# A change to a kernel

A Trainium2 kernel in raw Bass. Each change is traced through the code before it is run; then its result is given, and at the end why.

## The kernel

This version passes the check below. Parts that the changes do not touch are left out, as marked.

~~~python
from contextlib import ExitStack
import concourse.bass as bass
from concourse import mybir
ALU = mybir.AluOpType
ACT = mybir.ActivationFunctionType
AX = mybir.AxisListType.X
F8 = mybir.dt.float8e4
F32, BF16, F16 = mybir.dt.float32, mybir.dt.bfloat16, mybir.dt.float16
U8, I8, U32, I32 = mybir.dt.uint8, mybir.dt.int8, mybir.dt.uint32, mybir.dt.int32
P = 128
EPS = 1e-5
SLOPE = 0.2
SLOPE3 = 0.1
GQ, GD = 40.0, 10.0
KEYS = 8
# ... lines 16 to 22 left out
        self.name, self.H, self.D, self.KB = name, H, D, KB
        self.C = D + 1
# ... lines 25 to 27 left out
def build(nc, x, adj, W1, a1, W2, a2, Wself, bself, Wneigh, bneigh, gamma, beta, WC, aC, W3, B3, out):
    B, N, F = x.shape
    T = N // P
    LA = Layer("gat_heads", W1.shape[0], W1.shape[2], 1)
    LB = Layer("gat_out", 1, F, W1.shape[0] * W1.shape[2] // P)
    LC = Layer("gat_mid", 4, WC.shape[1] // 4, 1)
    HIDDEN = LA.H * LA.D
    KW = N + KEYS
# ... lines 36 to 39 left out
    LIST_LB, LIST_L3 = LA.H, T - 1
# ... lines 41 to 45 left out
    with ExitStack() as ctx:
# ... lines 47 to 52 left out
        X = sb("X", [P, T, F])
        Hn = sb("Hn", [P, T, F])
        X2 = sb("X2", [P, T, F])
        Hn2 = sb("Hn2", [P, T, F])
        Agg = sb("Agg", [P, T, F])
        best = sb("best", [P, KEYS, F])
        G = sb("G", [P, KEYS, F])
        idx = sb("idx", [P, 2, KEYS], U32)
        key = sb("key", [P, KW], F16)
        Zs = sb("Zs", [P, T * 2 * LA.C])[:, :]
        WHbuf = sb("WHbuf", [P, T * LA.H * LA.C])
        xcbuf = sb("xcbuf", [P, T * HIDDEN])
        Pbuf = sb("Pbuf", [P, 2, N])
        Rb = sb("Rb", [P, 2, N])
        hT = sb("hT", [P, 2, 2, P])
        iota = sb("iota", [P, N], F16)
        ident = sb("ident", [P, P])
# ... lines 70 to 72 left out
        before = sb("before", [T, T + 1])
# ... lines 74 to 80 left out
        for L in (LA, LB, LC):
            Wf[L] = dict(cat=sb(L.name + "_cat", [P, L.KB, L.H * L.D + 2 * L.H]),
                         f1=sb(L.name + "_f1", [P, L.KB, L.H]), f2=sb(L.name + "_f2", [P, L.KB, L.H]))
        Wsn = sb("Wsn", [P, 2, F])
        W3s = sb("W3s", [P, 2, F])
        rowsb = sb("rowsb", [P, 4, F])
        deg = sb("deg", [P, T])
        lone = sb("lone", [P, T])
# ... lines 89 to 91 left out
        small = sb("small", [P, 5, T])
        pooled = sb("pooled", [P, 2, F])
        count = sb("count", [P, 2, 1])
        stats = sb("stats", [P, T, 6])
# ... lines 96 to 113 left out
        xc = xcbuf[:, :].rearrange("p (t c) -> p t c", t=T)
# ... lines 115 to 118 left out
        Y = xcbuf[:, 0:T * F].rearrange("p (t f) -> p t f", t=T)
# ... lines 120 to 122 left out
        free_P = {LA: 2 * T, LB: 2, LC: 2 * T}
        marks = [half[:, k * (N // 4):(k + 1) * (N // 4)].bitcast(I32)
                 for half in (Hn2[:, :, :].rearrange("p t f -> p (t f)"), Pbuf[:, 0, :]) for k in range(4)]
# ... lines 126 to 132 stand in the diff
        x1 = nc.dram_tensor("x1", [B, P, T * F], F32, kind="Internal").ap()
        h1 = nc.dram_tensor("h1", [B, P, T * F], F32, kind="Internal").ap()
        bytes_A = nc.dram_tensor("bytes_A", [B * T, P, N], U8, kind="Internal").ap()
        bytes_AT = nc.dram_tensor("bytes_AT", [B * T, P, N], U8, kind="Internal").ap()
# ... lines 137 to 149 left out
        x1_in = sem("x1_in")
# ... lines 151 to 163 left out
        ln = [dict(root=sem(f"ln{k}_root"), st=sem(f"ln{k}_stats"), v=sem(f"ln{k}_chain"), h=sem(f"ln{k}_done")) for k in range(5)]
        S = {L: {k: sem(f"{L.name}_{k}") for k in (
# ... lines 166 to 195 left out
        maxima = sem("maxima")
        M = {m: {k: sem(f"{m}_{k}") for k in ("T", "hT", "W", "ev", "y")} for m in ("sage", "pool")}
        part = sem("part")
# ... lines 199 to 207 left out
        POST = {LA: 11, LB: 9, LC: 9}
        MINNED = {LA: 9, LB: 6}
        SPLITS, ROUNDED = 4, 3
        def plain(eng):
            eng.wait_ge(ready, 1)
        def settle(eng):
            eng.sem_inc(settled, 1)
        class Chain:
            def __init__(self, eng, s, start, total):
                self.eng, self.s, self.start, self.total, self.n = eng, s, start, total, 0
            def __call__(self, ins):
                self.n += 1
                ins.then_inc(self.s, 1)
                plain(self.eng)
# ... lines 222 to 242 stand in the diff
        def _(sp):
            loads = (
                (Wf[LA]["cat"][:, 0, 0:HIDDEN].rearrange("p (h d) -> p h d", h=LA.H), W1.rearrange("h f d -> f h d")),
                (Wf[LB]["cat"][:, :, 0:F], W2.rearrange("(k p) c -> p k c", p=P)),
# ... lines 247 to 281 left out
            def store_lists(b, t):
                lo = sp.value_load(cum[0:1, bass.ds(b * (T + 1) + t, 1)], min_val=0, max_val=ROUNDS)
                hi = sp.value_load(cum[0:1, bass.ds(b * (T + 1) + t + 1, 1)], min_val=0, max_val=ROUNDS)
                with sp.Fori(lo, hi) as r:
                    plain(sp)
                    sp.wait_ge(idx_ready, r + 1)
                    sp.dma_start(lists[bass.ds(r, 1)].rearrange("o p k -> (o p) k"), found_idx[:, :]).then_inc(list_in, 16)
# ... lines 289 to 292 left out
            def load(b, alone):
                with sp.Fori(0, T // 2) as tt:
                    for u in range(2):
                        rows = x[bass.ds(b, 1), bass.ds(tt * (2 * P) + u * P, P), :].rearrange("o p f -> (o p) f")
                        sp.dma_start(tile_of(X, tt * 2 + u), rows).then_inc(x_in, 16)
                        plain(sp)
# ... lines 299 to 305 stand in the diff
                exponentials(LA, 0, b)
                plain(sp)
                sp.wait_ge(cast_done, b * T + (T + 2))
# ... lines 309 to 329 left out
                sp.wait_ge(S[LA]["pe"], b * (LA.H * T) + LA.H * T + free_P[LA])
                sp.wait_ge(h0_out, b * 16 + 16)
                settle(sp)
# ... lines 333 to 345 stand in the diff
                sp.dma_start(table[1:N + 1, :].rearrange("(t p) f -> p t f", p=P), Hn[:, :, :]).then_inc(tab_in, 16)
                plain(sp)
                sp.wait_ge(tab_in, b * 16 + 16)
# ... lines 349 to 351 left out
            def restore(after, latest):
                plain(sp)
                sp.wait_ge(out_done, after * 16)
                sp.wait_ge(S[LA]["pe"], latest * (LA.H * T) + LA.H * T + free_P[LA])
# ... lines 356 to 364 stand in the diff
                for u in range(2):
                    head_rows(LC, 2, b, u, u)
                for pair in range(LC.H // 2):
                    for u in range(2):
                        if not alone:
                            head_lists((b + 1, *LIST_LC), pair, u)
                        if pair < LC.H // 2 - 1:
                            head_rows(LC, 2, b, pair * 2 + u + 2, u)
                plain(sp)
                sp.wait_ge(S[LC]["pe"], b * (LC.H * T) + LC.H * T + free_P[LC])
                settle(sp)
                with sp.Fori(0, T) as t:
                    sp.dma_start(tile_of(AT, t), of(bytes_A, b * T + t)).then_inc(A_in, 16)
            def last_layer(b, following, alone):
                if following is not None:
                    plain(sp)
                    sp.wait_ge(S[LC]["pe"], b * (LC.H * T) + LC.H * T + free_P[LC])
                    settle(sp)
                    load(following, False)
                plain(sp)
# ... lines 385 to 391 stand in the diff
            built = [0]
            def c(ins):
                built[0] += 1
                ins.then_inc(cchain, 1)
# ... lines 396 to 433 left out
            def tile(b, t, last):
# ... lines 435 to 441 left out
                with pool.Fori(lo + 1, hi) as r:
# ... lines 443 to 446 left out
                    for half in range(2):
# ... lines 448 to 452 left out
                        part = slice(half * KEYS // 2, (half + 1) * KEYS // 2)
# ... lines 454 to 484 left out
        def _(act):
            def norm(k, b, src, dst, func):
                plain(act)
                act.wait_ge(ln[k]["v"], b * LN_CHAIN + 5)
                act.activation(small[:, 4, :], small[:, 4, :], ACT.Sqrt, bias=eps[:, 0:1], scale=1.0 / F).then_inc(ln[k]["root"], 1)
                plain(act)
                act.wait_ge(ln[k]["v"], (b + 1) * LN_CHAIN)
                with act.Fori(0, T) as t:
                    act.activation(dst[:, bass.ds(t, 1), :], src[:, bass.ds(t, 1), :], func,
                                   bias=small[:, 1, bass.ds(t, 1)], scale=small[:, 0, bass.ds(t, 1)]).then_inc(ln[k]["h"], 1)
            def prepare(L, b):
                s = S[L]
                with act.Fori(0, T // 2) as tt:
# ... lines 498 to 504 left out
                    for u in range(2):
# ... lines 506 to 508 left out
                        for k, row in enumerate((f1row, f2row)):
                            act.activation(row[0:L.H, bass.ds(tt * (2 * P) + u * P, P)],
                                           ps[0:L.H, 4 + u, k * P:(k + 1) * P], ACT.Copy).then_inc(s["row"], 1)
# ... lines 512 to 523 left out
                act.wait_ge(s["hs"], b + 1)
                act.activation(hsum[:, 0:L.H * L.C], ps[:, 6, 0:L.H * L.C], ACT.Copy).then_inc(s["hsc"], 1)
            def elu_exp(L, n, h):
# ... lines 527 to 533 stand in the diff
                plain(act)
                act.wait_ge(s["sv"], m * SPLITS + k + 2)
                if k == 0:
                    act.wait_ge(s["pe"], m * T + T)
                v = V[L][u].rearrange("p t (g s c) -> p t g s c", g=2, s=3)[:, :, :, k, :]
                act.activation(v, Zs.rearrange("p (t g c) -> p t g c", t=T, g=2), ACT.Copy).then_inc(s["sa"], 1)
            def signs(L, b, h, u, following, ended):
# ... lines 541 to 544 left out
                for jb in range(T):
                    plain(act)
                    act.wait_ge(s["pe"], n * T + (jb + 1 + 2 * T - RING))
                    act.activation(marks[(u * T + jb) % RING].bitcast(I8), Rb[:, u, :], ACT.Sign,
                                   bias=q[:, jb, hs], scale=-1.0).then_inc(s["sg"], 1)
# ... lines 550 to 555 left out
            def heads(L, b):
# ... lines 557 to 560 left out
                with act.Fori(0, L.H // 2 - 1) as hh:
                    signs(L, b, hh * 2 + 1, 1, True, True)
                    signs(L, b, hh * 2 + 2, 0, True, True)
# ... lines 564 to 569 stand in the diff
                        cast(following, tt)
                    for u in range(2):
                        n = b * T + tt * 2 + u
                        plain(act)
                        act.wait_ge(M[m]["T"], n + 1)
                        act.wait_ge(M[m]["W"], n + 1)
                        act.activation(hT[:, u, :, :], ps[:, u, 0:2 * P].rearrange("p (k c) -> p k c", k=2),
                                       ACT.Copy).then_inc(M[m]["hT"], 1)
                    if results:
                        for u in range(2):
                            plain(act)
                            act.wait_ge(M[m]["W"], b * T + tt * 2 + (u + 3))
                            act.activation(Y[:, bass.ds(tt * 2 + u, 1), :],
                                           ps[:, 2 + u, 0:F].rearrange("p (o f) -> p o f", o=1), ACT.Copy).then_inc(M[m]["ev"], 1)
            def store_lists(b, t):
                lo = act.value_load(cum[0:1, bass.ds(b * (T + 1) + t, 1)], min_val=0, max_val=ROUNDS)
                hi = act.value_load(cum[0:1, bass.ds(b * (T + 1) + t + 1, 1)], min_val=0, max_val=ROUNDS)
                with act.Fori(lo, hi) as r:
                    plain(act)
                    act.wait_ge(idx_ready, r + 1)
                    act.dma_start(lists[bass.ds(r, 1)].rearrange("o p k -> (o p) k"), found_idx[:, :]).then_inc(list_in, 16)
            def cast(b, tt):
                for u in range(2):
# ... lines 593 to 596 left out
                    act.activation(stage_bf[:, u, :], stage_i32[:, u, :],
                                   ACT.Copy, accum_out=deg[:, bass.ds(tt * 2 + u, 1)]).then_inc(bf_done, 1)
                    act.activation(A[:, bass.ds(tt * 2 + u, 1), :], stage_i32[:, u, :].rearrange("p (o n) -> p o n", o=1),
                                   ACT.Copy, scale=float(ONE8)).then_inc(cast_done, 1)
# ... lines 601 to 607 stand in the diff
                act.wait_ge(lv, b * LV_CHAIN + LV_CHAIN)
                settle(act)
                plain(act)
                act.wait_ge(h0_out, b * 16 + 16)
                if not (alone or (isinstance(b, int) and b == 1)):
# ... lines 613 to 627 stand in the diff
                act.wait_ge(x1_out, (b + (1 if alone else 2)) * 32)
                settle(act)
                heads(LC, b)
            def last_layer(b, following, alone):
                norm(3, b, X2, Hn2, ACT.Relu)
                plain(act)
                act.wait_ge(ln[3]["h"], b * T + T)
                act.activation(PS3[:, :, 0:F], Hn2[:, :, :], ACT.Copy).then_inc(part, 1)
                for k in (1, 2):
                    plain(act)
                    act.wait_ge(rest_done, b * 2 + k)
                    act.activation(PS3[:, :, k * F:(k + 1) * F], rest, ACT.Copy).then_inc(part, 1)
                if not alone:
                    store_lists(b + 1, LIST_L3)
                plain(act)
                act.wait_ge(part, b * 3 + 3)
                operands("pool", b, True, following)
            act.sem_inc(cast_done, 2)
            for L in (LA, LB, LC):
                act.sem_inc(S[L]["hT"], 2)
                act.sem_inc(S[L]["row"], 4)
                act.sem_inc(S[L]["sg"], 2 * T)
            for m in ("sage", "pool"):
                act.sem_inc(M[m]["hT"], 2)
# ... lines 652 to 658 stand in the diff
                settle(dve)
# ... lines 660 to 665 stand in the diff
                mean_e, m2_e, mean_o, m2_o = (stats[:, :, i] for i in (1, 2, 4, 5))
                v(dve.tensor_tensor(small[:, 2, :], mean_e, mean_o, ALU.add))
                v(dve.tensor_tensor(small[:, 3, :], mean_e, mean_o, ALU.subtract))
# ... lines 669 to 679 stand in the diff
                with dve.Fori(0, T // 2) as tt:
                    for u in range(2):
                        n = b * T + tt * 2 + u
                        plain(dve)
                        dve.wait_ge(s["W"], n + 3)
                        dve.tensor_copy(wh[:, bass.ds(tt * 2 + u, 1), :, 0:L.D].rearrange("p o h d -> p (o h) d"),
                                        ps[:, 2 + u, 0:L.H * L.D].rearrange("p (h d) -> p h d", h=L.H)).then_inc(s["ev"], 1)
                        dve.tensor_copy(f2c[:, bass.ds(tt * 2 + u, 1), 0:2 * L.H].rearrange("p o h -> p (o h)"),
                                        ps[:, 2 + u, L.H * L.D:L.H * L.D + 2 * L.H]).then_inc(s["ev"], 1)
# ... lines 689 to 696 left out
                dve.wait_ge(s["ev"], (b + 1) * 2 * T + 4)
# ... lines 698 to 709 left out
                v(dve.tensor_tensor(wh, wh, d[:, :, 0:L.H].rearrange("p t (h o) -> p t h o", o=1).broadcast_to([P, T, L.H, L.C]),
                                    ALU.mult))
                v.end()
# ... lines 713 to 719 stand in the diff
                for jb in range(T):
                    plain(dve)
# ... lines 722 to 729 stand in the diff
                plain(dve)
                dve.wait_ge(s["sa"], m * ROUNDED + k)
                if k == 0:
                    hs = slice(h, h + 1) if isinstance(h, int) else bass.ds(h, 1)
                    w = WH(L)[:, :, hs, :].rearrange("p t o c -> p t (o c)")
                    dve.tensor_tensor(z[:, :, 0, :], w, q[:, :, hs].broadcast_to([P, T, C]), ALU.mult).then_inc(s["sv"], 1)
# ... lines 736 to 739 left out
            def mask(L, hn, u, between=()):
                s = S[L]
                for jb in range(T):
# ... lines 743 to 745 left out
                    dve.wait_ge(s["sg"], hn * T + (jb + 1 + 2 * T))
# ... lines 747 to 751 left out
            def finish_head(L, h, hn, lone):
                s, C, D = S[L], L.C, L.D
# ... lines 754 to 772 left out
                at = slice(h * D, (h + 1) * D) if isinstance(h, int) else bass.ds(h * D, D)
                if L is LC:
                    v(dve.tensor_tensor(X2[:, :, at], X2[:, :, at], o, ALU.add))
                else:
                    E = xc[:, :, at]
                    v(dve.tensor_scalar(E, o, 0.0, None, ALU.min))
                    plain(dve)
                    dve.wait_ge(s["e"], hn + 1)
                    v(dve.tensor_scalar(o, o, 0.0, -1.0, ALU.max, ALU.add))
                    v(dve.tensor_tensor(E, E, o, ALU.add))
                v.end()
            def finish(L, hn, lone):
# ... lines 785 to 791 stand in the diff
                plain(dve)
                dve.wait_ge(s["pe"], (hn + 1) * T + free_P[L])
                v(dve.tensor_tensor(zt, lone[:, :].rearrange("p (t o) -> p t o", o=1).broadcast_to([P, T, C]),
                                    hs.rearrange("p (o c) -> p o c", o=1).broadcast_to([P, T, C]), ALU.mult))
                full, w = T // L.per_bank, L.per_bank * C
                zf = Z[:, 0:full * w].rearrange("p (b c) -> p b c", b=full)
                v(dve.tensor_tensor(zf, zf, ps[:, 0:full, 0:w], ALU.add))
                v(dve.tensor_tensor(Z[:, full * w:], Z[:, full * w:], ps[:, full, 0:T * C - full * w], ALU.add))
                v(dve.reciprocal(rden[:, :], zt[:, :, L.D]))
                v(dve.tensor_tensor(o, o, rden[:, :].rearrange("p (t o) -> p t o", o=1).broadcast_to([P, T, L.D]), ALU.mult))
                v(dve.tensor_scalar(E, o, 0.0, None, ALU.min))
                plain(dve)
                dve.wait_ge(s["e"], hn + 1)
                v(dve.scalar_tensor_tensor(E, o, 0.0, E, ALU.max, ALU.add))
                plain(dve)
                dve.wait_ge(h0_in, hn * 16 + 16)
                v(dve.scalar_tensor_tensor(Hn[:, :, :], E, -1.0, Hn[:, :, :], ALU.add, ALU.add))
                v(dve.tensor_tensor(X[:, :, :], X[:, :, :], Hn[:, :, :], ALU.add))
                v.end()
            def heads(L, b, lone, lists=None):
                def head(h, pair, u, following, ended):
                    n = b * L.H + h
                    beside = []
# ... lines 815 to 832 left out
            def list_tiles(b, tiles, begin):
                parts = [part for t in tiles for part in list_tile(b, t)]
                return [(begin + k * (T - 1 - begin) // (len(parts) - 1), part) for k, part in enumerate(parts)]
            def list_tile(b, t):
                lo = []
                def number(t):
                    settle(dve)
                    return dve.value_load(cum[0:1, bass.ds(b * (T + 1) + t, 1)], min_val=0, max_val=ROUNDS)
                def keys():
                    v = Chain(dve, keyed, (b * T + t) * 3, 3)
                    v(dve.scalar_tensor_tensor(key[:, 0:N], A[:, bass.ds(t, 1), :].rearrange("p o n -> p (o n)"), 0.0, iota[:, :],
                                               ALU.is_gt, ALU.mult))
                    block_keys = key[:, bass.ds(t * P, P)]
                    v(dve.tensor_tensor(block_keys, block_keys, offdiag[:, :], ALU.mult))
                    v(dve.tensor_copy(key[:, N:N + 1], selfkey[:, bass.ds(t, 1)]))
                    v.end()
                    dve.sem_inc(removed, 1)
                def first_round():
                    lo.append(number(t))
                    greatest(lo[0])
                def other_rounds():
                    with dve.Fori(lo[0] + 1, number(t + 1)) as r:
                        dve.match_replace(key[:, :], keys8[:, :], key[:, :], 0.0).then_inc(removed, 1)
                        plain(dve)
                        dve.wait_ge(removed, r + 1)
                        greatest(r)
                return keys, first_round, other_rounds
# ... lines 860 to 877 left out
            for L, av in ((LA, Pbuf[:, 0, 0:2 * HIDDEN].rearrange("p (h e d) -> p h e d", h=LA.H, e=2)),
# ... lines 879 to 881 left out
                for k in range(L.KB):
                    for e, dst in ((0, w["f1"]), (1, w["f2"])):
                        wv = w["cat"][:, k, 0:L.H * L.D].rearrange("p (h d) -> p h d", h=L.H)
                        pv = prod[:, 0:L.H * L.D].rearrange("p (h d) -> p h d", h=L.H)
# ... lines 886 to 892 left out
                dve.sem_inc(S[L]["ev"], 4)
                dve.sem_inc(S[L]["pv"], 2 * POST[L])
# ... lines 895 to 898 left out
            dve.sem_inc(M["sage"]["ev"], 2)
# ... lines 900 to 902 left out
            def take(b, tt):
                for u in range(2):
# ... lines 905 to 907 left out
                    dve.tensor_scalar(AT[:, :, bass.ds(tt * (2 * P) + u * P, P)],
                                      psb[:, 3, :].rearrange("p (j i) -> p j i", j=T), float(NEG8), None,
                                      ALU.mult).then_inc(at_done, 1)
                    plain(dve)
                    dve.wait_ge(cast_done, n + 3)
                    dve.scalar_tensor_tensor(Dg[:, bass.ds(tt * 2 + u, 1), :].rearrange("p o c -> p (o c)"),
                                             A[:, bass.ds(tt * 2 + u, 1), bass.ds(tt * (2 * P) + u * P, P)].rearrange("p o c -> p (o c)"),
                                             0.0, identb[:, :], ALU.is_gt, ALU.mult).then_inc(dg_done, 1)
# ... lines 916 to 922 stand in the diff
                v = Chain(dve, lv, b * LV_CHAIN, LV_CHAIN)
                plain(dve)
                dve.wait_ge(dg_done, (b + 1) * T)
                v(dve.tensor_copy(lone_before[:, :], lone[:, :]))
                v(dve.tensor_reduce(aii[:, :], Dg, AX, ALU.add))
                v(dve.tensor_scalar(lone[:, :], deg[:, :], 0.0, None, ALU.is_equal))
                v(dve.tensor_tensor(aii[:, :], deg[:, :], aii[:, :], ALU.subtract))
                v(dve.scalar_tensor_tensor(selfkey[:, :], aii[:, :], 0.0, selfidx[:, :], ALU.is_equal, ALU.mult))
                plain(dve)
                dve.wait_ge(deg_ps, b + 1)
                v(dve.tensor_reduce(mdeg[:, 0:1], ps[0:T, 6, 0:P], AX, ALU.max))
                v(dve.tensor_scalar(mdegi[:, 0:1], mdeg[:, 0:1], float(KEYS - 1), None, ALU.add))
                v(dve.tensor_scalar(mdegi[:, 1:2], mdegi[:, 0:1], 3, None, ALU.arith_shift_right))
                v(dve.tensor_scalar(mdeg[:, 1:2], mdegi[:, 1:2], 2.0, None, ALU.max))
                prepare(LA, b)
                plain(dve)
                dve.wait_ge(cum_ps, b + 1)
                v(dve.tensor_scalar(cumf[:, :], ps[0:1, 5, 0:T + 1], base[:, 0:1], None, ALU.add))
                v(dve.tensor_copy(cum[:, bass.ds(b * (T + 1), T + 1)], cumf[:, :]))
                v(dve.tensor_copy(base[:, :], cumf[:, T:T + 1]))
                v.end()
                if not (alone or (isinstance(b, int) and b == 1)):
# ... lines 945 to 964 stand in the diff
                dve.wait_ge(ln[4]["h"], (b + 1) * T)
                for op, row in ((ALU.mult, 2), (ALU.add, 3)):
                    v(dve.tensor_tensor(Y, Y,
                                        rowsb[:, row:row + 1, :].broadcast_to([P, T, F]), op))
# ... lines 969 to 974 stand in the diff
                plain(dve)
                dve.wait_ge(x1_out, (b + (1 if alone else 2)) * 32)
                if alone:
                    heads(LC, b, lone)
                else:
                    heads(LC, b, lone_before, (b + 1, *LIST_LC))
            def last_layer(b, following, alone):
                statistics(3, b, X2)
                dve.memset(PS3[:, :, 3 * F:SP3], 1.0).then_inc(ones3, 1)
                plain(dve)
                dve.wait_ge(part, b * 3 + 1)
                dve.tensor_tensor(rest, Hn2[:, :, :], PS3[:, :, 0:F], ALU.subtract).then_inc(rest_done, 1)
                plain(dve)
                dve.wait_ge(part, b * 3 + 2)
                dve.tensor_tensor(rest, rest, PS3[:, :, F:2 * F], ALU.subtract).then_inc(rest_done, 1)
# ... lines 990 to 992 left out
                with dve.Fori(0, T // 2) as tt:
# ... lines 994 to 1003 left out
                    if following is not None:
                        take(following, tt)
                v = Chain(dve, M["pool"]["y"], b, 1)
                plain(dve)
# ... lines 1008 to 1022 stand in the diff
                        plain(pe)
                        if arrived:
                            pe.wait_ge(arrived, n + 1)
                        pe.wait_ge(s["hT"], n + 1)
                        for k in range(L.KB):
                            ins = pe.transpose(ps[:, u, k * P:(k + 1) * P],
                                               source[:, tt * 2 + u, k * P:(k + 1) * P],
                                               ident[:, :])
                        ins.then_inc(s["T"], 1)
                    for u in range(2):
                        n = b * T + tt * 2 + u
                        plain(pe)
                        pe.wait_ge(s["hT"], n + 3)
                        pe.wait_ge(s["ev"], n * 2 + 2)
# ... lines 1037 to 1039 left out
                        for e, wf in enumerate((w["f1"], w["f2"])):
                            for k in range(L.KB):
                                ins = pe.matmul(ps[0:L.H, 4 + u, e * P:(e + 1) * P], wf[:, k, :], hT[:, u, k, :],
                                                start=k == 0, stop=k == L.KB - 1)
                        ins.then_inc(s["W"], 1)
                plain(pe)
                pe.wait_ge(s["v"], b * PREP_CHAIN[L] + 2)
                pe.matmul(ps[:, 7, 0:L.H], ones[0:L.H, :], cdiag[0:L.H, 0:L.H], start=True, stop=True).then_inc(s["cb"], 1)
# ... lines 1048 to 1055 stand in the diff
                    rhs = WHbuf[:, jb * L.H * L.C:jb * L.H * L.C + L.width]
                    for i in range(T):
                        c0 = i % L.per_bank * L.width
# ... lines 1059 to 1064 stand in the diff
                pe.wait_ge(s["sa"], (hn + 1) * ROUNDED)
                for jb in range(T):
                    k = u * T + jb
# ... lines 1068 to 1070 left out
                    pe.wait_ge(s["p"], hn * T + (jb + 1))
                    settle(pe)
                    for i in range(T):
                        if jb == 0 and i % (T // 2) == 0:
                            plain(pe)
                            pe.wait_ge(s["pv"], (hn + 1) * POST[L] + (1 + i // (T // 2)))
                            settle(pe)
                        at = slice(i * P, (i + 1) * P)
                        both = ps[:, i // 2, i % 2 * 256:i % 2 * 256 + 256].rearrange("p (g x) -> p g x", g=2)
                        first = jb == 0 and i % 2 == 0
                        pe.matmul(both[:, :, 0:G], greater[:, at], v.rearrange("p (g x) -> p g x", g=2),
                                  start=first, stop=False, skip_group_check=True)
                        ins = pe.matmul(both[:, 0, 0:G], A8[:, jb, at], v[:, 0:G], start=False, stop=jb == T - 1, skip_group_check=True)
# ... lines 1084 to 1091 left out
            def square(m, b, weights, following=None):
                s = M[m]
                for tt in range(T // 2):
                    if m == "pool":
                        for u in range(2):
# ... lines 1097 to 1100 left out
                            for k in range(T):
                                ins = pe.matmul(ps[:, 4 + u, 0:3 * F + 1],
# ... lines 1103 to 1118 left out
                    for u in range(2):
# ... lines 1120 to 1123 left out
                        for k in range(2):
                            ins = pe.matmul(ps[:, 2 + u, 0:F], hT[:, u, k, :], weights[:, k, :], start=k == 0, stop=k == 1)
                        ins.then_inc(s["W"], 1)
            pe.sem_inc(at_ps, 2)
            for L in (LA, LB, LC):
                pe.sem_inc(S[L]["W"], 2)
                pe.sem_inc(S[L]["pe"], free_P[L])
            for m in ("sage", "pool"):
                pe.sem_inc(M[m]["W"], 2)
            pe.wait_ge(ready, 1)
            def transposed(b, tt, u):
# ... lines 1135 to 1138 left out
                for jb in range(T):
                    ins = pe.transpose(psb[:, 3, jb * P:(jb + 1) * P], stage_bf[:, u, jb * P:(jb + 1) * P], identb[:, :])
                ins.then_inc(at_ps, 1)
            def load(b, alone):
# ... lines 1143 to 1149 stand in the diff
                pe.transpose(ps[0:T, 6, 0:P], deg[:, :], ident[:, :]).then_inc(deg_ps, 1)
                prepare(LA, b, Hn, ln[0]["h"])
                plain(pe)
                pe.wait_ge(lv, b * LV_CHAIN + 9)
# ... lines 1154 to 1170 stand in the diff
                pe.wait_ge(part, (b + 1) * 3)
# ... lines 1172 to 1178 stand in the diff
    import concourse.bacc as bacc
    import numpy as np
    from concourse.bass_utils import run_bass_kernel_spmd
    nc = bacc.Bacc("TRN2", target_bir_lowering=False, num_devices=1)
    arrays, args = {}, []
    for name in _INS:
        a = np.ascontiguousarray(inputs[name])
        arrays["in_" + name] = a
        args.append(nc.dram_tensor("in_" + name, a.shape, mybir.dt.from_np(a.dtype), kind="ExternalInput").ap())
# ... lines 1188 to 1191 left out
~~~

## The check

Each version is built for the chip and then run in the instruction-level simulator with its race detector on. The run must end, and the outputs must be finite and agree with the reference within bounds. A version can fail by a data race, a semaphore race, a deadlock, NaN or inf, wrong values, a read of memory that it has not written, or a refusal by the build. The simulator fills memory that was never written with NaN and refuses most reads of bytes that still belong to an earlier tile.

## Change 1, to the kernel above

~~~diff
--- before.py
+++ after.py
@@ -126,7 +126,8 @@
         V = {L: [buffer[:, :, :].rearrange("p t f -> p (t f)").bitcast(BF16)[:, 0:T * 2 * L.G].rearrange("p (t x) -> p t x", t=T)
                  for buffer in pair] for L, pair in ((LA, (X2, Hn)), (LC, (X, Hn)))}
         def WH(L):
-            return WHbuf[:, 0:T * L.H * L.C].rearrange("p (t h c) -> p t h c", t=T, h=L.H)
+            at = T * LB.C if L is LC else 0
+            return WHbuf[:, at:at + T * L.H * L.C].rearrange("p (t h c) -> p t h c", t=T, h=L.H)
         ps = ctx.enter_context(nc.psum_tensor("ps", [P, 8, 512], F32))
         psb = ps[:, :, :].rearrange("p b c -> p (b c)").bitcast(BF16).rearrange("p (b c) -> p b c", b=4)
         table = nc.dram_tensor("table", [N + 1, F], F32, kind="Internal").ap()
@@ -222,21 +223,25 @@
                 self.eng.wait_ge(self.s, self.start + self.n)
             def end(self):
                 assert self.n == self.total, (self.n, self.total)
-        def pipeline(eng, load, first, second, last_layer):
+        def pipeline(eng, load, heads_of, beside, middle, last_layer):
             load(0, True)
-            first(0, True)
+            heads_of(0, True)
+            beside(0, None)
             if B > 1:
                 load(1, False)
-                first(1, False)
+                heads_of(1, False)
             if B > 2:
                 with eng.Fori(0, B - 2) as b:
-                    second(b, False)
+                    beside(b + 1, b)
+                    middle(b, False)
                     last_layer(b, b + 2, False)
-                    first(b + 2, False)
+                    heads_of(b + 2, False)
             if B > 1:
-                second(B - 2, False)
+                beside(B - 1, B - 2)
+                middle(B - 2, False)
                 last_layer(B - 2, None, False)
-            second(B - 1, True)
+            beside(None, B - 1)
+            middle(B - 1, True)
             last_layer(B - 1, None, True)
         block = ctx.enter_context(nc.Block())
         @block.sync
@@ -299,7 +304,7 @@
                         sp.wait_ge(cast_done, b * T + tt * 2 + (u + 1))
                         src = adj[bass.ds(b, 1), bass.ds(tt * (2 * P) + u * P, P), :].rearrange("o p n -> (o p) n")
                         sp.dma_start(stage_i32[:, u, :], src).then_inc(adj_in[u], 16)
-            def first(b, alone):
+            def heads_of(b, alone):
                 plain(sp)
                 sp.wait_ge(ln[0]["h"], b * T + T)
                 sp.dma_start(h0, flat(Hn)).then_inc(h0_out, 16)
@@ -333,13 +338,19 @@
                 sp.dma_start(flat(Hn), h0).then_inc(h0_in, 16)
                 if not alone:
                     restore(b, b)
+            def beside(b, other):
+                if b is None:
+                    restore(other + 1, other)
+                    return
                 exponentials(LB, 1, b)
                 sp.dma_start(Rb[:, 0, :], rrows[1, 0, :].partition_broadcast(P)).then_inc(S[LB]["rin0"], 16)
+                if other is not None:
+                    store_lists(b, LIST_LB)
                 plain(sp)
                 sp.wait_ge(ln[1]["h"], b * T + T)
                 sp.dma_start(of(h1, b), flat(Hn)).then_inc(x1_out, 16)
                 sp.dma_start(of(x1, b), flat(X)).then_inc(x1_out, 16)
-                if not alone:
+                if other is not None:
                     plain(sp)
                     sp.wait_ge(maxima, b)
                     settle(sp)
@@ -356,9 +367,7 @@
                 settle(sp)
                 sp.dma_start(flat(Hn2), of(h1, after - 1)).then_inc(x1_in, 16)
                 sp.dma_start(flat(X2), of(x1, after - 1)).then_inc(x1_in, 16)
-            def second(b, alone):
-                if alone:
-                    restore(b + 1, b)
+            def middle(b, alone):
                 with sp.Fori(0, T) as t:
                     sp.dma_start(tile_of(AT, t), of(bytes_AT, b * T + t)).then_inc(AT_in, 16)
                 exponentials(LC, 2, b)
@@ -385,7 +394,7 @@
                 sp.wait_ge(x_done, b + 1)
                 sp.dma_start(out[bass.ds(b, 1)].rearrange("o (t p) f -> p (o t) f", p=P), X2[:, :, :]).then_inc(out_done, 16)
             sp.sem_inc(out_done, 16)
-            pipeline(sp, load, first, second, last_layer)
+            pipeline(sp, load, heads_of, beside, middle, last_layer)
             sp.wait_ge(out_done, B * 16 + 16)
         @block.gpsimd
         def _(pool):
@@ -527,7 +536,7 @@
                 plain(act)
                 act.wait_ge(S[L]["pv"], n * POST[L] + MINNED[L] + 2 * POST[L])
                 E = xc[:, :, h * L.D:(h + 1) * L.D] if L is LA and isinstance(h, int) else \
-                    xc[:, :, bass.ds(h * L.D, L.D)] if L is LA else xcbuf[:, 0:T * L.D]
+                    xc[:, :, bass.ds(h * L.D, L.D)] if L is LA else xcbuf[:, T * F:2 * T * F]
                 act.activation(E, E, ACT.Exp).then_inc(S[L]["e"], 1)
             def rounded(L, m, u, k):
                 s = S[L]
@@ -564,6 +573,14 @@
                 signs(L, b, L.H - 1, 1, False, True)
                 if L is LA:
                     elu_exp(LA, b * LA.H + LA.H - 1, LA.H - 1)
+            def sage_operands(b):
+                s = M["sage"]
+                with act.Fori(0, T // 2) as tt:
+                    plain(act)
+                    act.wait_ge(s["T"], b * T + tt * 2 + 2)
+                    act.wait_ge(s["W"], b * T + tt * 2 + 2)
+                    act.activation(hT[:, :, :, :], ps[:, 6, :].rearrange("p (u k c) -> p u k c", u=2, k=2),
+                                   ACT.Copy).then_inc(s["hT"], 2)
             def operands(m, b, results, following=None):
                 with act.Fori(0, T // 2) as tt:
                     if following is not None:
@@ -601,7 +618,7 @@
             def load(b, alone):
                 with act.Fori(0, T // 2) as tt:
                     cast(b, tt)
-            def first(b, alone):
+            def heads_of(b, alone):
                 norm(0, b, X, Hn, ACT.Relu)
                 prepare(LA, b)
                 plain(act)
@@ -613,15 +630,17 @@
                     act.wait_ge(out_done, b * 16)
                 settle(act)
                 heads(LA, b)
-                prepare(LB, b)
-                if not alone:
-                    store_lists(b, LIST_LB)
-                elu_exp(LB, b, 0)
-                norm(1, b, X, Hn, ACT.Relu)
-            def second(b, alone):
-                operands("sage", b, False)
-                norm(4, b, Y, Y, ACT.Identity)
-                norm(2, b, X2, Hn2, ACT.Relu)
+            def beside(b, other):
+                if b is not None:
+                    prepare(LB, b)
+                if other is not None:
+                    sage_operands(other)
+                    norm(4, other, Y, Y, ACT.Identity)
+                    norm(2, other, X2, Hn2, ACT.Relu)
+                if b is not None:
+                    elu_exp(LB, b, 0)
+                    norm(1, b, X, Hn, ACT.Relu)
+            def middle(b, alone):
                 prepare(LC, b)
                 plain(act)
                 act.wait_ge(tab_in, (b + (1 if alone else 2)) * 16)
@@ -652,7 +671,7 @@
             act.sem_inc(M["pool"]["ev"], 2)
             act.sem_inc(list_in, 16)
             act.wait_ge(ready, 1)
-            pipeline(act, load, first, second, last_layer)
+            pipeline(act, load, heads_of, beside, middle, last_layer)
         @block.vector
         def _(dve):
             def statistics(k, b, src):
@@ -660,6 +679,10 @@
                 with dve.Fori(0, T) as t:
                     dve.bn_stats(stats[:, bass.ds(t, 1), :].rearrange("p o c -> p (o c)"),
                                  src[:, bass.ds(t, 1), :].rearrange("p o c -> p (o c)")).then_inc(ln[k]["st"], 1)
+                moments(k, b)
+            def moments(k, b):
+                deviations(k, b)()
+            def deviations(k, b):
                 plain(dve)
                 dve.wait_ge(ln[k]["st"], (b + 1) * T)
                 v = Chain(dve, ln[k]["v"], b * LN_CHAIN, LN_CHAIN)
@@ -669,11 +692,13 @@
                 v(dve.tensor_tensor(small[:, 4, :], m2_e, m2_o, ALU.add))
                 v(dve.scalar_tensor_tensor(small[:, 3, :], small[:, 3, :], F / 4, small[:, 3, :], ALU.mult, ALU.mult))
                 v(dve.tensor_tensor(small[:, 4, :], small[:, 4, :], small[:, 3, :], ALU.add))
-                plain(dve)
-                dve.wait_ge(ln[k]["root"], b + 1)
-                v(dve.reciprocal(small[:, 0, :], small[:, 4, :]))
-                v(dve.scalar_tensor_tensor(small[:, 1, :], small[:, 2, :], -0.5, small[:, 0, :], ALU.mult, ALU.mult))
-                v.end()
+                def inverse():
+                    plain(dve)
+                    dve.wait_ge(ln[k]["root"], b + 1)
+                    v(dve.reciprocal(small[:, 0, :], small[:, 4, :]))
+                    v(dve.scalar_tensor_tensor(small[:, 1, :], small[:, 2, :], -0.5, small[:, 0, :], ALU.mult, ALU.mult))
+                    v.end()
+                return inverse
             def prepare(L, b):
                 s, wh = S[L], WH(L)
                 settle(dve)
@@ -713,7 +738,6 @@
                 plain(dve)
                 dve.wait_ge(s["hsc"], b + 1)
             def weigh(L, slot, loaded, h, hn, between=()):
-                after = dict(between)
                 s = S[L]
                 plain(dve)
                 dve.wait_ge(s[f"rin{slot}"], loaded)
@@ -722,8 +746,9 @@
                     dve.wait_ge(s["pe"], hn * T + (jb + 1))
                     dve.scalar_tensor_tensor(tiles_P[jb % 2], Rb[:, slot, :], q[:, jb, h], AT[:, jb, :],
                                              ALU.max, ALU.mult).then_inc(s["p"], 1)
-                    if jb in after:
-                        after[jb]()
+                    for at, work in between:
+                        if at == jb:
+                            work()
             def split(L, m, h, u, k):
                 s, C = S[L], L.C
                 z = Zs.rearrange("p (t g c) -> p t g c", t=T, g=2)
@@ -785,7 +810,7 @@
                 s, C = S[L], L.C
                 v = Chain(dve, s["pv"], (hn + 2) * POST[L], POST[L])
                 Z = Pflat[:, 0:T * C]
-                E = xcbuf[:, 0:T * L.D].rearrange("p (t c) -> p t c", c=L.D)
+                E = xcbuf[:, T * F:2 * T * F].rearrange("p (t c) -> p t c", c=L.D)
                 zt = Z.rearrange("p (t c) -> p t c", c=C)
                 o = zt[:, :, 0:L.D]
                 hs = hsum[:, 0:C]
@@ -916,7 +941,7 @@
             def load(b, alone):
                 with dve.Fori(0, T // 2) as tt:
                     take(b, tt)
-            def first(b, alone):
+            def heads_of(b, alone):
                 plain(dve)
                 dve.wait_ge(x_in, (b + 1) * T * 16)
                 statistics(0, b, X)
@@ -945,20 +970,37 @@
                     plain(dve)
                     dve.wait_ge(out_done, b * 16)
                 heads(LA, b, lone, (b, *(LIST_ALL if alone else LIST_LA)))
-                prepare(LB, b)
-                weigh(LB, 0, (b + 1) * 16, slice(0, 1), b, () if alone else list_tiles(b, [LIST_LB], 1))
-                finish(LB, b, lone)
-                statistics(1, b, X)
-            def second(b, alone):
-                with dve.Fori(0, T // 2) as tt:
-                    for u in range(2):
-                        plain(dve)
-                        dve.wait_ge(M["sage"]["W"], b * T + tt * 2 + (u + 3))
-                        dve.tensor_tensor(Y[:, bass.ds(tt * 2 + u, 1), :].rearrange("p o f -> p (o f)"), ps[:, 2 + u, 0:F],
-                                          rowsb[:, 0, :], ALU.add).then_inc(M["sage"]["ev"], 1)
-                plain(dve)
-                dve.wait_ge(M["sage"]["ev"], (b + 1) * T + 2)
-                statistics(4, b, Y)
+            def sage_sums(b, p):
+                plain(dve)
+                dve.wait_ge(M["sage"]["W"], b * T + (2 * p + 4))
+                dve.tensor_tensor(Y[:, 2 * p:2 * p + 2, :], ps[:, 7, 0:2 * F].rearrange("p (t f) -> p t f", t=2),
+                                  rowsb[:, 0:1, :].broadcast_to([P, 2, F]), ALU.add).then_inc(M["sage"]["ev"], 2)
+            def sage_statistics(b, p):
+                plain(dve)
+                dve.wait_ge(M["sage"]["ev"], b * T + (2 * p + 4))
+                for t in (2 * p, 2 * p + 1):
+                    dve.bn_stats(stats[:, t, :], Y[:, t, :]).then_inc(ln[4]["st"], 1)
+            def beside(b, other):
+                rest_of = []
+                between = [] if other is None or b is None else list(zip((0, 1, 2), list_tile(b, LIST_LB)))
+                if other is not None:
+                    for p in range(T // 2):
+                        between.append((p + 4, lambda p=p: sage_sums(other, p)))
+                        between.append((p + 5, lambda p=p: sage_statistics(other, p)))
+                    between.append((T // 2 + 4, lambda: rest_of.append(deviations(4, other))))
+                    between.append((T // 2 + 5, lambda: rest_of[0]()))
+                if b is None:
+                    for at, work in sorted(between, key=lambda part: part[0]):
+                        work()
+                else:
+                    prepare(LB, b)
+                    weigh(LB, 0, (b + 1) * 16, slice(0, 1), b, between)
+                if other is not None:
+                    joined(other)
+                if b is not None:
+                    finish(LB, b, lone)
+                    statistics(1, b, X)
+            def joined(b):
                 v = Chain(dve, M["sage"]["y"], b * 3, 3)
                 plain(dve)
                 dve.wait_ge(x1_in, (b + 1) * 32)
@@ -969,6 +1011,7 @@
                 v(dve.scalar_tensor_tensor(X2[:, :, :], Y, 0.0, X2[:, :, :], ALU.max, ALU.add))
                 v.end()
                 statistics(2, b, X2)
+            def middle(b, alone):
                 prepare(LC, b)
                 plain(dve)
                 dve.wait_ge(AT_in, (b + 1) * (T * 16))
@@ -1008,15 +1051,18 @@
                 dve.wait_ge(M["pool"]["ev"], (b + 1) * T + 2)
                 v(dve.scalar_tensor_tensor(Y, Y, SLOPE3, Y, ALU.mult, ALU.max))
                 dve.tensor_tensor(X2[:, :, :], X2[:, :, :], Y, ALU.add).then_inc(x_done, 1)
-            pipeline(dve, load, first, second, last_layer)
+            pipeline(dve, load, heads_of, beside, middle, last_layer)
         @block.tensor
         def _(pe):
-            def prepare(L, b, source, arrived):
+            def prepare(L, b, source, arrived, alone=False):
                 s, w = S[L], Wf[L]
                 W = L.H * L.D + 2 * L.H
-                if not arrived:
+                if L is LB:
                     plain(pe)
                     pe.wait_ge(S[LA]["pv"], ((b + 1) * LA.H + 2) * POST[LA])
+                if L is LC:
+                    plain(pe)
+                    pe.wait_ge(S[LB]["pv"], (b + (2 if alone else 3)) * POST[LB] + 3)
                 for tt in range(T // 2):
                     for u in range(2):
                         n = b * T + tt * 2 + u
@@ -1048,8 +1094,39 @@
                 plain(pe)
                 pe.wait_ge(s["v"], b * PREP_CHAIN[L] + 6)
                 pe.matmul(ps[:, 6, 0:L.H * L.C], ones[:, :], hpart[:, 0:L.H * L.C], start=True, stop=True).then_inc(s["hs"], 1)
-            def sums(L, hn):
+            def sage_turned(b, p):
+                s = M["sage"]
+                plain(pe)
+                pe.wait_ge(s["hT"], b * T + (2 * p + 2))
+                for u in range(2):
+                    pe.transpose(ps[:, 6, 2 * u * P:(2 * u + 1) * P], Hn2[:, 2 * p + u, :], ident[:, :])
+                    ins = pe.transpose(ps[:, 6, (2 * u + 1) * P:(2 * u + 2) * P], Agg[:, 2 * p + u, :], ident[:, :])
+                ins.then_inc(s["T"], 2)
+            def sage_product(b, p):
+                s = M["sage"]
+                plain(pe)
+                pe.wait_ge(s["hT"], b * T + (2 * p + 4))
+                pe.wait_ge(s["ev"], b * T + (2 * p + 2))
+                for u in range(2):
+                    for k in range(2):
+                        ins = pe.matmul(ps[:, 7, u * F:(u + 1) * F], hT[:, u, k, :], Wsn[:, k, :], start=k == 0, stop=k == 1)
+                ins.then_inc(s["W"], 2)
+            def sage_arrived(b):
+                plain(pe)
+                pe.wait_ge(maxima, b + 1)
+                pe.wait_ge(x1_in, (b + 1) * 32)
+            def sage_step(b, jb):
+                if jb == 1:
+                    sage_arrived(b)
+                if 2 <= jb < T // 2 + 2:
+                    sage_product(b, jb - 2)
+                if 1 <= jb < T // 2 + 1:
+                    sage_turned(b, jb - 1)
+            def sums(L, hn, other):
                 s = S[L]
+                if other is not None:
+                    plain(pe)
+                    pe.wait_ge(s["hsc"], hn + 1)
                 for jb in range(T):
                     plain(pe)
                     pe.wait_ge(s["p"], hn * T + (jb + 1))
@@ -1059,6 +1136,8 @@
                         ins = pe.matmul(ps[:, i // L.per_bank, c0:c0 + L.width], tiles_P[jb % 2][:, i * P:(i + 1) * P], rhs,
                                         start=(jb == 0 and i % L.per_bank == 0), stop=(jb == T - 1), skip_group_check=True)
                     ins.then_inc(s["pe"], 1)
+                    if other is not None:
+                        sage_step(other, jb)
             def head(L, hn, u):
                 s, G = S[L], L.G
                 plain(pe)
@@ -1143,7 +1222,7 @@
                 with pe.Fori(0, T // 2) as tt:
                     for u in range(2):
                         transposed(b, tt, u)
-            def first(b, alone):
+            def heads_of(b, alone):
                 plain(pe)
                 pe.wait_ge(at_done, b * T + (T + 2))
                 settle(pe)
@@ -1154,17 +1233,17 @@
                 settle(pe)
                 pe.matmul(ps[0:1, 5, 0:T + 1], mdeg[:, 1:2], before[:, :], start=True, stop=True).then_inc(cum_ps, 1)
                 heads(LA, b)
+            def beside(b, other):
+                if b is None:
+                    for jb in range(T // 2 + 2):
+                        sage_step(other, jb)
+                    return
                 prepare(LB, b, xc, None)
                 plain(pe)
                 pe.wait_ge(S[LB]["v"], (b + 1) * PREP_CHAIN[LB])
-                sums(LB, b)
-            def second(b, alone):
-                plain(pe)
-                pe.wait_ge(maxima, b + 1)
-                pe.wait_ge(S[LB]["pv"], (b + (2 if alone else 3)) * POST[LB] + 3)
-                pe.wait_ge(x1_in, (b + 1) * 32)
-                square("sage", b, Wsn)
-                prepare(LC, b, Hn2, ln[2]["h"])
+                sums(LB, b, other)
+            def middle(b, alone):
+                prepare(LC, b, Hn2, ln[2]["h"], alone)
                 heads(LC, b)
             def last_layer(b, following, alone):
                 plain(pe)
@@ -1172,7 +1251,7 @@
                 pe.wait_ge(ones3, b + 1)
                 pe.wait_ge(A_in, (b + 1) * (T * 16))
                 square("pool", b, W3s, following)
-            pipeline(pe, load, first, second, last_layer)
+            pipeline(pe, load, heads_of, beside, middle, last_layer)
 _INS = ["x", "adj", "L0_gnn_W1", "L0_gnn_a1", "L0_gnn_W2", "L0_gnn_a2", "L1_gnn_W_self", "L1_gnn_b_self", "L1_gnn_W_neigh",
         "L1_gnn_b_neigh", "L1_gnn_gamma", "L1_gnn_beta", "L2_gnn_W", "L2_gnn_a", "L3_gnn_W", "L3_gnn_B"]
 def kernel(**inputs):
~~~

### Trace

1. Hunks in order.
- `WH(LC)` moves to offset `T * LB.C` in `WHbuf`.
- `pipeline` splits into `heads_of`, `beside(b, other)` and `middle`.
- SP: takes over `store_lists(b, LIST_LB)`; the lone `restore` moves into `beside(None, ..)`.
- ACT: `E` of LB moves to `xcbuf[:, T*F:2*T*F]`; new `sage_operands` copies bank 6 to `hT`; `beside` orders prepare(LB), sage, norms 4 and 2, `elu_exp`, norm 1.
- DVE: `deviations`/`inverse` split; `between` becomes a list; `E` moves; `sage_sums` reads bank 7 and writes `Y`; `joined` runs before `finish(LB)`.
- PE: the `S[LB]["pv"]` wait moves into `prepare(LC)`; `sage_turned` writes bank 6, `sage_product` writes bank 7, both inside `sums`, after a wait on `hsc`.

2. Sizes. The matmul `hT[:, u, k, :]` is P wide and `Wsn` is `[P, 2, F]`, with `Hn2[:, t, :]` transposed into P partitions, so F = 128. `psb[:, 3, :]` holds 2048 bf16 split into T blocks of P, so T = 16. LB.C = 129, and `per_bank` 3 gives `full` = 5 and banks 0 to 5 for `sums`; the definition of `per_bank` is left out. Banks 6 and 7 are outside that range.

3. Sage counters. Presets: `hT` 2, `W` 2, `ev` 2, `T` 0. For other = 0, p = 0: `sage_turned` waits `hT` ≥ 2, met; `T` becomes 2. ACT at tt = 0 waits `T` ≥ 2 and `W` ≥ 2, and `hT` becomes 4. `sage_product(0)` waits `hT` ≥ 4 and `ev` ≥ 2; `W` becomes 4. `sage_sums(0)` waits `W` ≥ 4; `ev` becomes 4. At p = 7: turned needs `hT` ≥ 16 (copy 6 done), product needs `hT` ≥ 18 and `ev` ≥ 16 (sums 6 done), and all counters end 16 higher. ACT tt = 1 waits `W` ≥ 4, so `hT` is rewritten only after product 0. Each increment of 2 is gated by the previous round.

4. Can DVE and PE block each other? PE runs product(p) after tile jb = p + 2; DVE runs `sage_sums(p)` after its jb = p + 4. Product(1) at PE jb = 3 needs `sage_sums(0)`, after DVE jb = 4. DVE jb = 4 waits `s["pe"] ≥ hn*T + 5` with preset `free_P[LB]` = 2, so PE tiles 0 to 2 done, or 3 increments. PE tile 2 increments before its `sage_step`: met. DVE jb = 5 needs `pe` ≥ 6, tile 3's increment, which comes before `sage_step(3)` but after `sage_step(2)`: product(0), turned(1). Met. DVE jb = 4 needs tile 2, after `sage_step(1)`: `sage_arrived`. Then `sage_sums(0)` needs product(0), at step 2. PE step 3 gets `ev` = 4. DVE jb = 6 needs tile 4, after step 3, which needed sums(0). The pattern repeats without a cycle; the last entry, T//2 + 5 = 13, is under 16.

5. `sage_arrived(other)` waits `maxima ≥ other + 1` and `x1_in`. `restore(b, b)` is in SP's `heads_of(b)`, ahead of `beside`. The gathers for `maxima` of batch 0 use its lists, all stored in `heads_of(0, True)` by `LIST_ALL`, and `table`, written in `beside(0, None)`. For other = 1 (b = 2), the lists of batch 1 were finished at `LIST_L3` in `last_layer(0)`, and the table in `beside(1, 0)` after `maxima ≥ 1`. The Pool side is left out.

6. SP `store_lists(b, LIST_LB)`. It follows the `Rb` load that `weigh` needs, so DVE reaches jb = 0 to 2, and `greatest` gets its `list_in` from SP. The `value_load` of `cum` for batch b on SP: `cum` is written in DVE's `heads_of(b)` before `heads(LA)`, and SP waited `S[LA]["pe"]` for all heads, then `settle(sp)`. Further waits precede it in `exponentials`, left out. Is `lists` or `found_idx` shared with ACT's DMA on one `list_in`? Each round waits `idx_ready ≥ r + 1`, and the gate in `greatest` is left out.

7. Bank 6 and 7 hand-over. `prepare(LB)` ends with bank 6 read by ACT (`hsc`); `sums` waits `hsc ≥ hn + 1`. Bank 7 (`cb`) is read in DVE's prepare chain, and PE waits `S[LB]["v"] ≥ (b + 1) * PREP_CHAIN[LB]`. In `beside(None, B-1)`: the previous PE work is `square("pool")` of `last_layer(B-2)`, banks 0 to 5 as printed, and `heads(LC)` with `ps[:, i // 2, ..]`, banks 0 to 7. `sage_arrived` waits `x1_in` from `restore`, which waits `out_done ≥ B*16`, the store after `x_done(B-2)`; that closes both banks. Afterwards `prepare(LC)` writes 6 and 7 after DVE's `s["v"]` chain, past `joined`.

8. `hT` hand-over. ACT's first sage copy overwrites `hT` read by `prepare(LB)` matmuls; it waits `T`, incremented by a later PE transpose, and the Trainium skill, "TensorE: Matmul & The Clock Gate", states matmuls complete in program order. Into `prepare(LC)`: ACT writes `hT` after norm 4, which follows all sage products through `ln[4]`.

9. `Y` over `xc`. `Y` = `xcbuf[0:2048]` is now written during `weigh(LB)`. `xc` was read by `prepare(LB)` transposes; `sage_sums` waits `W` from later PE work, closed. `E` at `[2048:4096]` is disjoint from `Y` and fits when HIDDEN ≥ 256; eight `marks` and `KB = HIDDEN // P` fit that, the exact value is not printed.

10. `small` and `stats` are shared among norms 4, 2 and 1. `deviations(4)` writes `small[2:5]` during `weigh`; the last ACT reader is norm 0 of batch b, long finished through `heads(LA)`. `joined` waits `ln[4]["h"]`, then `statistics(2)` writes `small`. Next DVE runs `finish(LB)` and `statistics(1)`, whose `inverse` writes `small[:, 0:2]` while ACT norm 2 reads them as scale and bias. `finish` waits `s["e"] ≥ hn + 1`, incremented by `elu_exp`, issued after norm 2 on ACT; `inverse` also waits `root` from a later ACT Sqrt. No wait of DVE on `ln[2]["h"]` is printed. The Trainium skill, "PSUM — Partial Sum Buffer", gives ScalarE a strict FIFO queue, so a later activation's completion follows norm 2's reads. `Chain` waits order DVE's own `small` accesses; `statistics` starts with `settle(dve)`, but `sage_statistics` writes `stats` without one, after statistics 0's chain completed under its waits.

11. `WHbuf`. LC.H*LC.C = 4*33 = 132; offset 16*129 = 2064, end 4176, within T*LA.H*LA.C of at least 16*(256 + H) = 4096 + 16H, needing H ≥ 5; eight heads give 4224. `sums` reads from offset 0 with `jb * L.H * L.C`, LB only. The offset keeps DVE's `prepare(LC)` writes off LB's region, though `finish` already waited for `sums`. Readers of LC use `WH(L)` in `split` and prepare.

12. Removed waits. `maxima` and `x1_in` return in `sage_arrived`; the `pv` wait, guarding banks 0 to 5, returns in `prepare(LC)` with identical values. ACT order: norm 2 needs DVE `joined`, which precedes `finish`; `elu_exp` follows, no cycle. `sage_statistics` waits `ev` before reading `Y`. `X2`, read-modified in `joined`, waits `x1_in`; its use as `V[LA]` ended before `restore`.

13. No certain fault follows from the printed lines. The riskiest new access is `statistics(1)` rewriting `small` after norm 2, closed by `dve.wait_ge(s["e"], hn + 1)` and the `root` wait through ACT order; next comes the `cum` load on SP. A race remains possible; the forecast is a pass.

Verdict before the run: it passes the check (chance of passing: 62 in 100).

### Result

The version passed the check. It also gave the right result on a Trainium2 chip.

## Why change 1 passed

A near version failed with a data race:

~~~text
PsumBankConflict: PSUM bank conflict (core 0): DVE READ(ps) and the earlier PE WRITE(ps) both use PSUM bank 6, partitions 0-31, and nothing orders them: the earlier instruction is PE instruction #9414 and engine DVE is only synchronized with PE instructions through #9410.
Prior Instruction I-20391 :  PE Matmult out=[dt.float32@ps_set+3200:[[4096, 128], [1, 128]]] in=[dt.float32@ident_set:[[128, 128], [1, 128]], dt.float32@Agg_set+256:[[2048, 128], [1, 128]]] start_tensor_calc=True stop_tensor_calc=True is_transpose=True tile_size=(128, 128) tile_position=(0, 0)  update:S[sage_T]++1
[cut]
~~~

From that version to this one (the hunks that bear on the fault; 3 others are left out):

~~~diff
--- before.py
+++ after.py
@@ -574,5 +574,13 @@
                 if L is LA:
                     elu_exp(LA, b * LA.H + LA.H - 1, LA.H - 1)
-            def operands(m, b, bank, results, following=None):
+            def sage_operands(b):
+                s = M["sage"]
+                with act.Fori(0, T // 2) as tt:
+                    plain(act)
+                    act.wait_ge(s["T"], b * T + tt * 2 + 2)
+                    act.wait_ge(s["W"], b * T + tt * 2 + 2)
+                    act.activation(hT[:, :, :, :], ps[:, 6, :].rearrange("p (u k c) -> p u k c", u=2, k=2),
+                                   ACT.Copy).then_inc(s["hT"], 2)
+            def operands(m, b, results, following=None):
                 with act.Fori(0, T // 2) as tt:
                     if following is not None:
@@ -964,8 +972,8 @@
                 heads(LA, b, lone, (b, *(LIST_ALL if alone else LIST_LA)))
             def sage_sums(b, p):
-                for t in (2 * p, 2 * p + 1):
-                    plain(dve)
-                    dve.wait_ge(M["sage"]["W"], b * T + (t + 3))
-                    dve.tensor_tensor(Y[:, t, :], ps[:, 6 + t % 2, 2 * P:2 * P + F], rowsb[:, 0, :], ALU.add).then_inc(M["sage"]["ev"], 1)
+                plain(dve)
+                dve.wait_ge(M["sage"]["W"], b * T + (2 * p + 4))
+                dve.tensor_tensor(Y[:, 2 * p:2 * p + 2, :], ps[:, 7, 0:2 * F].rearrange("p (t f) -> p t f", t=2),
+                                  rowsb[:, 0:1, :].broadcast_to([P, 2, F]), ALU.add).then_inc(M["sage"]["ev"], 2)
             def sage_statistics(b, p):
                 plain(dve)
@@ -1089,18 +1097,19 @@
             def sage_turned(b, p):
                 s = M["sage"]
-                for t in (2 * p, 2 * p + 1):
-                    plain(pe)
-                    pe.wait_ge(s["hT"], b * T + (t + 1))
-                    pe.transpose(ps[:, 6 + t % 2, 0:P], Hn2[:, t, :], ident[:, :])
-                    pe.transpose(ps[:, 6 + t % 2, P:2 * P], Agg[:, t, :], ident[:, :]).then_inc(s["T"], 1)
+                plain(pe)
+                pe.wait_ge(s["hT"], b * T + (2 * p + 2))
+                for u in range(2):
+                    pe.transpose(ps[:, 6, 2 * u * P:(2 * u + 1) * P], Hn2[:, 2 * p + u, :], ident[:, :])
+                    ins = pe.transpose(ps[:, 6, (2 * u + 1) * P:(2 * u + 2) * P], Agg[:, 2 * p + u, :], ident[:, :])
+                ins.then_inc(s["T"], 2)
             def sage_product(b, p):
                 s = M["sage"]
-                for t in (2 * p, 2 * p + 1):
-                    plain(pe)
-                    pe.wait_ge(s["hT"], b * T + (t + 3))
-                    pe.wait_ge(s["ev"], b * T + (t + 1))
+                plain(pe)
+                pe.wait_ge(s["hT"], b * T + (2 * p + 4))
+                pe.wait_ge(s["ev"], b * T + (2 * p + 2))
+                for u in range(2):
                     for k in range(2):
-                        ins = pe.matmul(ps[:, 6 + t % 2, 2 * P:2 * P + F], hT[:, t % 2, k, :], Wsn[:, k, :], start=k == 0, stop=k == 1)
-                    ins.then_inc(s["W"], 1)
+                        ins = pe.matmul(ps[:, 7, u * F:(u + 1) * F], hT[:, u, k, :], Wsn[:, k, :], start=k == 0, stop=k == 1)
+                ins.then_inc(s["W"], 2)
             def sage_arrived(b):
                 plain(pe)
~~~

The place most open to failure is the SAGE work run inside `sums`, where banks 0 to 5 are taken and only 6 and 7 remain. The rule, from the message and from the Trainium skill, "PSUM — Partial Sum Buffer": two engines on one bank and quadrant need an order, even at different columns.

The near version put both uses in one bank: transposes in `ps[:, 6 + t % 2, 0:P]` and `P:2 * P`, the product in `2 * P:2 * P + F`. `sage_step` issues `sage_turned` for the next pair right after `sage_product`, waiting only on `s["hT"]`. The DVE read waits only on `M["sage"]["W"]`, which covers the product and not the later transposes. The message names the `Agg` transpose into bank 6, I-20391; offset 256 is tile 2. The DVE read is cut, likely `sage_sums` of tile 0.

This version gives each bank one reader. Bank 6 holds transposes, read by ACT under `s["T"]` and rewritten after `pe.wait_ge(s["hT"], b * T + (2 * p + 2))`. Bank 7 holds products, read by DVE under `W` and rewritten after `pe.wait_ge(s["ev"], b * T + (2 * p + 2))`.

The trace in hindsight. Step 3 decided it: its counts close banks 6 and 7 and recount correctly. No step named the one-reader-per-bank split as the protection; step 13 ranked `small` as riskiest.

Step 4 also recounts correctly: DVE and PE form no cycle. 

Steps 2, 5, 6, 7 and 11 rested on left-out lines or guessed sizes (`per_bank`, the Pool side, `greatest`, `LA.H`). The run settles, for the check, the doubts on `small`, SP's `cum` load and the `WHbuf` bound.

To carry over. When a change packs two TensorE outputs into spare PSUM banks, check for each bank that every other engine's read is ordered against every TensorE write to that bank, the next round's writes at other columns included.
